# A change to a kernel

A Trainium2 kernel in Tile. Each change is traced through the code before it is run; then its result is given, and at the end why.

## The inputs

From the reference program:

~~~python
kernel_name = 'mk_gnn_ffn_d4_gnn_r8_32a928'
~~~

The reference program's inputs, by name, type and shape:

~~~text
x: float32 [256, 768]
src: int32 [4096]
dst: int32 [4096]
edge_type_3: int32 [4096]
L0_gnn_query_embs: float32 [8, 64, 768]
L0_gnn_W_rel1: float32 [3, 768, 768]
L0_gnn_W_root1: float32 [768, 768]
L0_gnn_b1: float32 [768]
L0_gnn_W_rel2: float32 [3, 768, 768]
L0_gnn_W_root2: float32 [768, 768]
L0_gnn_b2: float32 [768]
L0_gnn_Wg: float32 [768, 1536]
L0_gnn_bg: float32 [768]
L0_gnn_Wq: float32 [768, 1536]
L0_gnn_bq: float32 [768]
L0_ffn_g1: float32 [768]
L0_ffn_b1: float32 [768]
L0_ffn_g2: float32 [768]
L0_ffn_b2: float32 [768]
L0_ffn_Wr: float32 [768]
L0_ffn_br: float32 []
L0_ffn_Wq: float32 [768, 768]
L0_ffn_bq: float32 [768]
L0_ffn_Wk: float32 [768, 768]
L0_ffn_bk: float32 [768]
L0_ffn_Wv: float32 [768, 768]
L0_ffn_bv: float32 [768]
L0_ffn_Wo: float32 [768, 768]
L0_ffn_bo: float32 [768]
L0_ffn_Wm: float32 [768, 768]
L0_ffn_bm: float32 [768]
L0_ffn_W1: float32 [768, 384]
L0_ffn_bf1: float32 [384]
L0_ffn_W2: float32 [384, 768]
L0_ffn_bf2: float32 [768]
L1_gnn_W1: float32 [768, 1024]
L1_gnn_a_src1: float32 [4, 256]
L1_gnn_a_dst1: float32 [4, 256]
L1_gnn_b1: float32 [1024]
L1_gnn_g1: float32 [1024]
L1_gnn_be1: float32 [1024]
L1_gnn_Wr1: float32 [768, 1024]
L1_gnn_br1: float32 [1024]
L1_gnn_W2: float32 [1024, 768]
L1_gnn_a_src2: float32 [1, 768]
L1_gnn_a_dst2: float32 [1, 768]
L1_gnn_b2: float32 [768]
L1_gnn_g2: float32 [768]
L1_gnn_be2: float32 [768]
L1_gnn_Wr2: float32 [1024, 768]
L1_gnn_br2: float32 [768]
L1_ffn_Wr: float32 [8, 768]
L1_ffn_Wi: float32 [8, 384, 768]
L1_ffn_bi: float32 [8, 384]
L1_ffn_Wo: float32 [8, 768, 384]
L1_ffn_bo: float32 [8, 768]
L2_gnn_W1: float32 [1024, 768]
L2_gnn_att_src1: float32 [8, 128]
L2_gnn_att_dst1: float32 [8, 128]
L2_gnn_b1: float32 [1024]
L2_gnn_W2: float32 [768, 1024]
L2_gnn_att_src2: float32 [1, 768]
L2_gnn_att_dst2: float32 [1, 768]
L2_gnn_b2: float32 [768]
L2_ffn_gate_w: float32 [8, 768]
L2_ffn_gate_b: float32 [8]
L2_ffn_W1: float32 [8, 768, 768]
L2_ffn_B1: float32 [8, 768]
L2_ffn_W3: float32 [8, 768, 768]
L2_ffn_B3: float32 [8, 768]
L2_ffn_W2: float32 [8, 384, 768]
L2_ffn_B2: float32 [8, 768]
L2_ffn_Ws1: float32 [768, 768]
L2_ffn_Bs1: float32 [768]
L2_ffn_Ws3: float32 [768, 768]
L2_ffn_Bs3: float32 [768]
L2_ffn_Ws2: float32 [384, 768]
L2_ffn_Bs2: float32 [768]
L3_gnn_W: float32 [64, 64]
L3_gnn_attn_l: float32 [1, 12, 64]
L3_gnn_attn_r: float32 [1, 12, 64]
L3_gnn_W_res: float32 [64, 64]
L3_ffn_W_qkv: float32 [2304, 768]
L3_ffn_b_qkv: float32 [2304]
L3_ffn_W_gate: float32 [8, 768]
L3_ffn_b_gate: float32 [8]
L3_ffn_A: float32 [8, 16, 768]
L3_ffn_B_lora: float32 [8, 2304, 16]
L3_ffn_W_proj: float32 [768, 768]
L3_ffn_b_proj: float32 [768]
~~~

## The kernel

This version passes the check below. Parts that the changes do not touch are left out, as marked.

~~~python
from contextlib import ExitStack
import concourse.bass as bass
import concourse.tile as tile
from concourse import mybir
from concourse._compat import with_exitstack
from concourse.masks import make_identity
F32 = mybir.dt.float32
BF16 = mybir.dt.bfloat16
F16 = mybir.dt.float16
I32 = mybir.dt.int32
AF = mybir.ActivationFunctionType
OP = mybir.AluOpType
# ... lines 13 to 15 left out
P = 128
N = 256
NC = 2
D = 768
KD = D // P
NE = 4096
NREL = 3
NB, LQ = 8, 64
# ... lines 24 to 35 left out
COL_AT = {}
# ... lines 37 to 41 left out
SMALL_AT = {}
# ... lines 43 to 47 left out
def graph_ffn_stack_kernel(ctx: ExitStack, tc: tile.TileContext, a: dict, out: bass.AP):
# ... lines 49 to 55 left out
    def one_bank(tag, name):
        return psum.tile([P, 512], F32, tag=tag, name=name, bufs=2 if tag == "al" else 1)
# ... lines 58 to 77 left out
    pin = tc.keep_in_program_order
    def mm_t(ps, w, lo, xT, kcs, start=True, stop=True, fixed=False):
# ... lines 80 to 100 left out
    def col(name, i):
        at = COL_AT[name] + i
# ... lines 103 to 163 left out
        ps = bank("ps_router")
# ... lines 165 to 171 left out
    def attention(pool, qT, kT, v, ctxT):
# ... lines 173 to 192 left out
        def mix(hp, pr):
            pt = pool.tile([P, 2, NC, N], F32, tag="at_pt", name="at_pt", bufs=2)
            for j in range(2):
                ps = bank("ps_pt").rearrange("p (k n) -> p k n", k=NC)
                for k in range(NC):
                    for c in range(NC):
                        nc.tensor.transpose(ps[:, k, c * P:(c + 1) * P], pr[:, j, c, k * P:(k + 1) * P], ident)
                (nc.vector.tensor_copy if j == 0 else nc.scalar.copy)(pt[:, j, :, :], ps)
            ps = bank("ps_ctx")[:, :N]
            for k in range(NC):
                for j in range(2):
                    h = 2 * hp + j
                    nc.tensor.matmul(ps[j * 64:(j + 1) * 64, :], v[:, k, h * 64:(h + 1) * 64], pt[:, j, k, :],
                                     start=k == 0, stop=k == NC - 1)
            nc.scalar.copy(ctxT[:, hp, :], ps)
        ahead = [weigh(0), weigh(1)]
        for hp in range(KD):
            mix(hp, ahead.pop(0))
            if hp + 2 < KD:
                ahead.append(weigh(hp + 2))
    def dots(pool, a2, xl, c, H, C, ws, heads):
        for h in heads:
            for w, r in enumerate(ws):
# ... lines 216 to 218 left out
    def gat(pool, xl, H, C, a2, cnt, neg, clamp, post, by_pair, ready=None, spread=None, fill=None, depth=6):
        heads = range(0, H, 2)
        units = [(h, d) for h in heads for d in range(NC)] if by_pair else [(h, d) for d in range(NC) for h in heads]
        w, half = min(2, H), H * C // 2
        wide = min(C, half)
        spreads, zs, rs, pts, tps, accs, due = {}, {}, {}, {}, {}, {}, []
        def source(h, d):
            if h in spreads:
                return
            if ready is not None:
                ready(h)
            spreads[h] = ps = one_bank("al", "ps_row").rearrange("p (k n) -> p k n", k=2)
            if spread is not None:
# ... lines 232 to 237 left out
        def summed(h, d):
            zs[h, d] = z = pool.tile([P, 2, N], F32, tag="gat_z", name="gat_z", bufs=depth)
            for j in range(w):
                pin(nc.scalar.activation(z[:, j, :], spreads[h][:, j, :], AF.Identity, bias=a2[:, 1, d, h + j:h + j + 1]))
        def leaky(h, d):
            z = zs[h, d]
            pin(nc.vector.scalar_tensor_tensor(z[:, :w], z[:, :w], 0.2, z[:, :w], op0=OP.mult, op1=OP.max))
        def least(h, d):
            z = zs[h, d]
# ... lines 247 to 251 left out
        def exps(h, d, m):
            for j in range(w):
                pin(nc.scalar.activation(zs[h, d][:, j, :], zs[h, d][:, j, :], AF.Exp, bias=m[:, j:j + 1], scale=-1.0))
        def counted(h, d):
            if d not in rs:
                rs[d] = st([P, H], f"gat_s{H}")
            z = zs[h, d]
# ... lines 259 to 261 left out
        def turn(h, d):
            tps[h, d] = ps = one_bank("sd" if units.index((h, d)) % 2 else "qy", "ps_pt").rearrange(
                "p (h s n) -> p h s n", h=2, s=NC)
            for j in range(w):
                for s in range(NC):
                    pin(nc.tensor.transpose(ps[:, j, s, :], zs[h, d][:, j, s * P:(s + 1) * P], ident))
        def keep(h, d):
            pts[h, d] = pt = pool.tile([P, 2, NC, P], F32, tag="gat_pt", name="gat_pt", bufs=3)
            pin(nc.scalar.copy(pt[:, :w], tps[h, d][:, :w]))
        def mix(h, d):
            if d not in accs:
                accs[d] = acc2("gat_acc")
            for lo in range(h * C, (h + w) * C, wide):
                i, at, j = lo // half, lo % half, lo // C - h
                for s in range(NC):
                    pin(nc.tensor.matmul(accs[d][:, i, at:at + wide], pts[h, d][:, j, s, :], xl[:, s, lo:lo + wide],
                                         start=s == 0, stop=s == NC - 1))
            if by_pair and (h + w) % (H // 2) == 0:
                due.append((d, range(h + w - H // 2, h + w)))
            elif not by_pair and h + w == H:
                due.append((d, range(H)))
# ... lines 283 to 288 left out
        for t in range(-3, n + 3):
# ... lines 290 to 306 left out
            if fill is not None:
                fill()
            if 0 <= t - 2 < n:
                mix(*units[t - 2])
        for args in due:
            settle(*args)
    def scaled(dst, acc, r, C, H, hs, d, plus):
        half = H * C // 2
        if H == 1:
            pin(nc.vector.scalar_tensor_tensor(halves(dst[:, d, :]), acc[:, :, :half], r, halves(plus), op0=OP.mult, op1=OP.add))
            return
        for h in hs:
            i, at, s = h * C // half, h * C % half, slice(h * C, (h + 1) * C)
            pin(nc.vector.scalar_tensor_tensor(dst[:, d, s], acc[:, i, at:at + C], r[:, h:h + 1], plus[:, s],
                                               op0=OP.mult, op1=OP.add))
    def products(w, xT, kcs, m, put):
        h = m // 2
        for c in range(NC):
            acc = acc2("side_acc")
            for i in range(2):
                for k in range(kcs):
                    pin(nc.tensor.matmul(acc[:, i, :h], xT[:, k, c * P:(c + 1) * P], w(k, i * h, (i + 1) * h),
                                         start=k == 0, stop=k == kcs - 1))
                    yield
            put(c, acc[:, :, :h])
    held = ctx.enter_context(tc.tile_pool(name="keep", bufs=1, space=bass.MemoryType.DRAM))
    def bias_store(pool, name, n, w):
        at, m = COL_AT[name], w * 8 * n
        ps = bank("ps_b")
        nc.tensor.transpose(ps[:m, :P], cols[:, at:at + m], ident)
        turned = pool.tile([m, P], F32, name=f"b_turned{n}")
        nc.vector.tensor_copy(turned, ps[:m, :P])
        stored = held.tile([m, P], F32, name=f"{name}_stored")
        nc.gpsimd.dma_start(stored, turned)
        return stored
    def bias_load(pool, out, stored, n, w):
# ... lines 343 to 345 left out
        for g in range(3):
            for i in range(w):
                nc.gpsimd.dma_start(full[g * 32:g * 32 + 8, i, :].rearrange("e (i f) -> e i f", i=n),
                                    stored[i * 8 * n:(i + 1) * 8 * n, :].rearrange("(e i) f -> e i f", e=8))
# ... lines 350 to 358 left out
    relT = rel_ctx.enter_context(tc.tile_pool(name="relp", bufs=1)).tile([P, NC, NREL, N], F32, name="relT")
    kept = held.tile([P, NC, N], F32, name="kept")
    dram = rel_ctx.enter_context(tc.tile_pool(name="dram", bufs=2, space=bass.MemoryType.DRAM))
    with tc.tile_pool(name="g0", bufs=1) as g0, tc.tile_pool(name="g0t", bufs=2) as g0t, \
            tc.tile_pool(name="g0s", bufs=3) as g0s, tc.tile_pool(name="g0w", bufs=5) as g0w:
        def wtile(name, shape):
            n = shape[0] * shape[1]
            return g0w.tile([P, 2048], F32, tag="z", name=name)[:, :n].rearrange("p (a b) -> p a b", a=shape[0])
        def feature_tile(name):
            return g0t.tile([P, KD, N], F32, tag="t", name=name)
        xn = wtile("xn", (NC, D))
        hT = feature_tile("xT")
        ahead = [spread_of(x, D, c) for c in range(NC)]
        for c in range(NC):
            norm(x, xn, D, c, spread=ahead[c])
            turn_chunk(xn, hT, KD, c)
        def z_of(w, hT, z, c, i, fixed=False):
            ps = acc2("ps_z")[:, 0, :384] if fixed else bank("ps_z")[:, :384]
            for k in range(KD):
                mm = nc.tensor.matmul(ps, hT[:, k, c * P:(c + 1) * P], w(k, i * 384, (i + 1) * 384),
                                      start=k == 0, stop=k == KD - 1)
                if fixed:
                    pin(mm)
            nc.scalar.copy(z[:, c, i * 384:(i + 1) * 384], ps)
        ws = [load_w(a["L0_gnn_W_rel1"][r], "w_rel") for r in range(NREL)]
# ... lines 384 to 390 left out
        zs = [wtile("z", (NC, D)) for _ in range(NREL)]
        pieces = [(r, c, i) for r in range(NREL) for c in range(NC) for i in range(2)]
        with tc.tile_pool(name="graph", bufs=1) as gp, tc.tile_pool(name="onehot", bufs=5) as oh:
            iota_i = gp.tile([P, NREL * N], I32, name="iota_i")
            nc.gpsimd.iota(iota_i, pattern=[[1, NREL * N]], base=0, channel_multiplier=0)
# ... lines 396 to 402 left out
            iota_h = gp.tile([P, NREL * N], F16, name="iota_h")
            nc.vector.tensor_copy(iota_h, iota_i)
            stored = {n: bias_store(gp, n, m, w) for n, m, w in (("L2_ffn_B1", 6, 2), ("L1_ffn_bi", 3, 1))}
            accs = [acc2(f"cnt_acc{s}") for s in range(NC)]
            last = NE // P - 1
            for e in range(NE // P):
                src1 = oh.tile([P, N], BF16, name="src1")
                nc.vector.tensor_scalar(src1, iota_h[:, :N], idf[:, 0, e:e + 1], None, op0=OP.is_equal)
                key1 = oh.tile([P, NREL * N], BF16, name="key1")
                nc.vector.tensor_scalar(key1, iota_h, key[:, e:e + 1], None, op0=OP.is_equal)
                for s in range(NC):
                    for i in range(2):
                        nc.tensor.matmul(accs[s][:, i, :384], src1[:, s * P:(s + 1) * P], key1[:, i * 384:(i + 1) * 384],
                                         start=e == 0, stop=e == last)
                if e % 4 == 3:
                    r, c, i = pieces.pop(0)
                    z_of(ws[r], hT, zs[r], c, i)
            for s in range(NC):
                nc.vector.tensor_copy(halves(relT[:, s, :, :].rearrange("p r n -> p (r n)")), accs[s][:, :, :384])
# ... lines 422 to 424 left out
            for i in range(2):
                for s in range(NC):
                    nc.tensor.matmul(deg[:, i, :384], ones,
                                     relT[:, s, :, :].rearrange("p r n -> p (r n)")[:, i * 384:(i + 1) * 384],
                                     start=s == 0, stop=s == NC - 1)
            allT = gp.tile([P, NC, N], F32, name="allT")
            nc.vector.tensor_tensor(allT, relT[:, :, 0, :], relT[:, :, 1, :], OP.add)
            nc.vector.tensor_tensor(allT, allT, relT[:, :, 2, :], OP.add)
            rdeg = gp.tile([P, NREL, N], F32, name="rdeg")
            nc.vector.tensor_scalar(halves(rdeg.rearrange("p r n -> p (r n)")), deg[:, :, :384], 1.0, None, op0=OP.max)
            nc.vector.reciprocal(rdeg, rdeg)
            for s in range(NC):
                nc.vector.tensor_tensor(relT[:, s, :, :], relT[:, s, :, :], rdeg, OP.mult)
            for r, c, i in pieces:
                z_of(ws[r], hT, zs[r], c, i)
# ... lines 440 to 461 left out
        steps, pending = [0], []
        def later(n, *fns):
            pending.append((steps[0] + n, fns))
        def flush():
            due = [e for e in pending if e[0] <= steps[0]]
            pending[:] = [e for e in pending if e[0] > steps[0]]
            for _, fns in sorted(due, key=lambda e: e[0]):
                for fn in fns:
                    fn()
        def split3(ps, name, then):
            t = g0s.tile([P, 576], F32, tag="stg", name=name)
            parts = t.bitcast(BF16).rearrange("p (s d) -> p s d", s=3)
            later(0, lambda: pin(nc.scalar.copy(parts[:, 0, :], ps)))
            later(1, lambda: pin(nc.vector.tensor_tensor(ps, ps, parts[:, 0, :], OP.subtract)))
            later(6, lambda: pin(nc.scalar.copy(parts[:, 1, :], ps)))
            later(7, lambda: pin(nc.vector.tensor_tensor(parts[:, 2, :], ps, parts[:, 1, :], OP.subtract)))
            later(7, lambda: then(parts))
        def q_terms(w, c, i):
            fs = slice(i * 384, (i + 1) * 384)
            ps = side_bank("ps_qg")[:, :384]
            for k in range(KD):
                pin(nc.tensor.matmul(ps, qT[:, k, c * P:(c + 1) * P], w(k, i * 384, (i + 1) * 384),
                                     start=k == 0, stop=k == KD - 1))
                if k < KD - 1:
                    yield
# ... lines 487 to 494 left out
            yield
        def node_terms(w, hT, c, i):
            fs = slice(i * 384, (i + 1) * 384)
            ps = side_bank("ps_hg")[:, :384]
            for k in range(KD):
                pin(nc.tensor.matmul(ps, hT[:, k, c * P:(c + 1) * P], w(k, i * 384, (i + 1) * 384),
                                     start=k == 0, stop=k == KD - 1))
                if k < KD - 1:
                    yield
            def place(parts):
                rows = dram.tile([P, 3, 384], BF16, tag="rows", name="hg_rows")
# ... lines 506 to 515 left out
                        nc.sync.dma_start(gb[64 + s * 16:80 + s * 16, u, c * 4 + j0:(c + 1) * 4, fs], v[u, s][:, j0:, :])
            split3(ps, "hg", place)
            yield
        al_ps = {}
        def alpha_nodes(w, hT, c):
            al_ps[c] = [one_bank("al", "ps_alpha")[:, :384] for _ in range(2)]
            for i in range(2):
                for k in range(KD):
# ... lines 524 to 535 stand in the diff
                    pin(nc.tensor.matmul(al_ps[c][i], qiT[:, f, c * P:(c + 1) * P], w(f, i * 384, (i + 1) * 384),
                                         start=False, stop=f == KD - 1))
                    yield
        def blend(hT, qiT, nT, qy, c):
            cs = slice(c * P, (c + 1) * P)
            als = []
            def take():
# ... lines 543 to 549 stand in the diff
                at = 256 if c == 0 or t != 1 else 0
                th = qy[:, at:at + 256].rearrange("p (k n) -> p k n", k=2)
                old, new = hT[:, ks, cs], nT[:, ks, cs]
                sg = []
                def turn_up(t=t, th=th, ks=ks, sg=sg):
                    tag = "sd" if c == 0 or t == 0 else "al"
                    sg.append(one_bank(tag, "ps_blend")[:, :256].rearrange("p (k n) -> p k n", k=2))
                    for k in range(2):
                        o = t * 2 + k
                        pin(nc.tensor.transpose(sg[0][:, k, :], als[o // 3][:, (o % 3) * P:(o % 3 + 1) * P], ident))
                    pin(nc.scalar.activation(th, qiT[:, ks, cs], AF.Tanh))
                def weigh(t=t, th=th, old=old, new=new, sg=sg):
                    pin(nc.vector.tensor_tensor(new, th, old, OP.subtract))
# ... lines 563 to 571 stand in the diff
            return iter(())
        def residual(hT, c):
            while c == 0 and pending:
                yield
            for t in range(2):
                yield from pause(6)
                ps = one_bank("sd", "ps_h")[:, :384]
                for k in range(3):
                    pin(nc.tensor.transpose(ps[:, k * P:(k + 1) * P], hT[:, t * 3 + k, c * P:(c + 1) * P], ident))
                xs = x[:, c, t * 384:(t + 1) * 384]
                pin(nc.vector.tensor_tensor(xs, ps, xs, OP.add))
        def run(*gens):
            for g in gens:
                for _ in g:
                    steps[0] += 100
                    flush()
                steps[0] += 100
                flush()
# ... lines 590 to 597 stand in the diff
            gT = feature_tile("gT")
            for o in range(KD):
                ps = bank("ps_rgcn")[:, :N]
# ... lines 601 to 608 stand in the diff
            wb = load_w(a["L0_gnn_WqBT"], "w_qb")
            qiT = g0.tile([P, KD, N], F32, tag="qiT", name="qiT")
            nT = feature_tile("nT")
# ... lines 612 to 617 stand in the diff
                                 lambda: q_terms(w_gb, 2, 0), lambda: q_terms(w_gb, 3, 0),
# ... lines 619 to 625 stand in the diff
                beside = chained(lambda: node_terms(w_ga, gT, 1, 1), lambda: pause(10), lambda: alpha_nodes(wa, gT, 0),
                                 lambda: alpha_gates(wb, qiT, 0), lambda: blend(gT, qiT, nT, qy, 0),
                                 lambda: pause(3), lambda: alpha_nodes(wa, gT, 1), lambda: alpha_gates(wb, qiT, 1))
            def form(b, f):
                fs = slice(f * P, (f + 1) * P)
                g = wtile("gate", (NPB, LQ))
                for u in range(2):
                    acc = acc2("gate_acc")
                    for i in range(2):
                        pin(nc.tensor.matmul(acc[:, i, :], ga[:, b, fs], sela, start=True, stop=False))
# ... lines 636 to 641 stand in the diff
                return g
            def total(b, f, g):
                pin(nc.vector.tensor_reduce(qiT[:, f, b * NPB:(b + 1) * NPB], g, AX.X, OP.add))
                summed[b, f] = steps[0]
            half = NB // 2
            units = [(b, f) for b in range(half) for f in range(KD)]
            units += [(b, f) for f in range(KD) for b in range(half, NB)]
            waiting, before = [], None
            for n, (b, f) in enumerate(units):
                q = qT[:, f, b * LQ:(b + 1) * LQ]
                if n % 3 == 2:
                    at = (n // 3) % 4 * LQ
                    q_ps = qy[:, at:at + LQ]
                    pin(nc.scalar.copy(q_ps, q))
                g = form(b, f)
                if n % 3 != 2:
                    pin(nc.gpsimd.tensor_tensor(g, g, q[:, None, :].to_broadcast([P, NPB, LQ]), OP.mult))
                    waiting.append((b, f, g))
                    continue
                late, waiting = waiting, []
                if before is not None:
                    total(*before)
                total(*late[0])
                pin(nc.vector.tensor_tensor(g, g, q_ps[:, None, :].to_broadcast([P, NPB, LQ]), OP.mult))
# ... lines 666 to 680 stand in the diff
            blend(gT, qiT, nT, qy, 1)
# ... lines 682 to 688 stand in the diff
                run(residual(hT, 0), residual(hT, 1))
        gate_ctx.close()
    rel_ctx.close()
    rows = ctx.enter_context(tc.tile_pool(name="rows", bufs=5))
    masks = ctx.enter_context(tc.tile_pool(name="masks", bufs=1))
    cnt = masks.tile([P, NC, N], F32, name="cnt")
    nc.sync.dma_start(cnt, kept)
    neg = masks.tile([P, NC, N], F32, name="neg")
    cnt1 = masks.tile([P, NC, N], F32, name="cnt1")
    neg1 = masks.tile([P, NC, N], F32, name="neg1")
    def wide(name):
        return masks.tile([P, 2048], F32, tag="wide", name=name)
    def normed():
        return wide("xn")[:, :NC * D].rearrange("p (c d) -> p c d", c=NC)
# ... lines 703 to 707 left out
    with tc.tile_pool(name="f0", bufs=4) as f0, tc.tile_pool(name="f0t", bufs=5) as f0t, \
            tc.tile_pool(name="f0a", bufs=3) as f0a:
# ... lines 710 to 715 left out
        nT = tr("nT")
# ... lines 717 to 719 left out
        ahead = [spread_of(hs, D, c) for c in range(NC)]
        for c in range(NC):
            norm(hs, nrm, D, c, g_row, b_row, ahead[c])
            turn_chunk(nrm, nT, KD, c)
        before = f0a.tile([P, NC, N], F32, name="before", bufs=1)
# ... lines 725 to 728 left out
        ps = bank("ps_score")[:, :N]
        for k in range(KD):
            nc.tensor.matmul(ps, col("L0_ffn_Wr", k).to_broadcast([P, P]), nT[:, k, :], start=k == 0, stop=k == KD - 1)
        sc = f0a.tile([P, N], F32, name="sc", bufs=1)
        at = SMALL_AT["L0_ffn_br"]
        nc.scalar.activation(sc, ps, AF.Sigmoid, bias=smalls[:, at:at + 1])
# ... lines 735 to 755 left out
        ps = bank("ps_pool")
# ... lines 757 to 763 left out
        for dst, wn in ((aT, "L0_ffn_Wq"), (kT, "L0_ffn_Wk")):
            w = load_w(a[wn], "w_qk")
            for o in range(KD):
                ps = bank("ps_qk")[:, :N]
                mm_t(ps, w, o * P, nT, KD)
                if dst is aT:
# ... lines 770 to 775 left out
        for c in range(NC):
            acc = acc2("v_acc")
            mm_n(acc, w, nT, KD, c, D)
# ... lines 779 to 787 left out
        for f in range(KD):
            nc.vector.scalar_tensor_tensor(mT[:, f, :], sc, pooled[:, f:f + 1], nT[:, f, :], op0=OP.mult, op1=OP.add)
# ... lines 790 to 830 left out
    def plan(tiles):
        base, room, jump, more = [0] * 8, [0] * 8, [0] * 8, []
        for u, parts in enumerate(tiles):
            at = u * P
            for r, first, n in parts:
                if first == 0:
                    base[r] = at
                assert base[r] + first == at
                room[r] += n
                at += n
        for r in range(8):
            if room[r] < min(N, 2 * N // (r + 1)):
                jump[r] = (len(tiles) + len(more)) * P - room[r] - base[r]
                more.append(r)
        return base, room, jump, more
# ... lines 846 to 848 left out
        ps = bank("ps_pos")
# ... lines 850 to 875 left out
    def dispatch(pool, plan_t, mask, before, total, is_r):
# ... lines 877 to 902 left out
        places = tmp([P, NC, 2], "places")
        nc.vector.tensor_scalar(places[:, :, 0], ends[:, :, 0], 8192.0, None, op0=OP.add)
        nc.vector.tensor_scalar(places[:, :, 1], ends[:, :, 1], -8192.0, None, op0=OP.add)
        def rest(cw, first, n):
# ... lines 907 to 912 left out
            nc.vector.tensor_scalar(rel, places, float(first * P), None, op0=OP.subtract)
            mix = neg1.rearrange("p c (j n) -> p c j n", j=2)
            mixT = [cnt1[:, u, :] for u in range(n)]
            for u in range(n):
                for c in range(NC):
                    for j in range(2):
                        nc.vector.tensor_scalar(mix[:, c, j, :], count_up[:, u * P:(u + 1) * P], rel[:, c, j:j + 1],
                                                weights[:, c, j:j + 1], op0=OP.is_equal, op1=OP.mult)
                nc.vector.tensor_tensor(mix[:, :, 0, :], mix[:, :, 0, :], mix[:, :, 1, :], OP.add)
                ps = bank("ps_mix")[:, :N]
                for c in range(NC):
                    nc.tensor.transpose(ps[:, c * P:(c + 1) * P], mix[:, c, 0, :], ident)
                nc.scalar.copy(mixT[u], ps)
            kept = tmp([P, NC, 2], "row_kept")
            nc.vector.tensor_scalar(kept, rel, 0.0, None, op0=OP.is_lt)
            nc.vector.scalar_tensor_tensor(kept, rel, float(n * P), kept, op0=OP.is_ge, op1=OP.add)
            nc.vector.tensor_tensor(weights, weights, kept, OP.mult)
            rows = tmp([P, NC, 2], "rows", I32)
            nc.vector.tensor_tensor(rows, places, kept, OP.mult)
            return rows, weights, mixT
        is_e = tmp([72, 8], "is_e", BF16)
        t = tmp([72, 8, 8], "is_e8")
        nc.vector.tensor_tensor(t, is_r[:72], sel[:, None, :].to_broadcast([72, 8, 8]), OP.mult)
# ... lines 936 to 943 stand in the diff
                                        op0=OP.add, op1=OP.is_equal)
        ps = bank("ps_slot")
        for u in range(n):
            for q in range(4):
                pin(nc.tensor.matmul(ps[:, u:u + 1], hot[:, q, u * P:(u + 1) * P], token[:, q // 2:q // 2 + 1],
                                     start=q == 0, stop=q == 3))
        slots = pool.tile([P, n], I32, name=name)
        nc.vector.tensor_copy(slots, ps[:, :n])
        return slots
    def down_t(acc, gT, w, c, cwT, b):
        for i in range(2):
            for k in range(3):
                pin(nc.tensor.matmul(acc[:, i, :384], gT[:, k, c * P:(c + 1) * P], w(k, i * 384, (i + 1) * 384),
# ... lines 957 to 961 left out
    def tile_t(pool, xg, name):
        t = pool.tile([P, KD, P], F32, name=name)
        for k in range(0, KD, 3):
# ... lines 965 to 967 left out
            nc.scalar.copy(t[:, k:k + 3, :], ps)
        return t
    def first_rows(pool, places, name):
        at = pool.tile([P, NC, P], F32, name="first_at")
        for c in range(NC):
            nc.vector.tensor_scalar(at[:, c, :], count_up[:, :P], places[:, c, 0:1], None, op0=OP.is_equal)
            nc.vector.scalar_tensor_tensor(at[:, c, :], count_up[:, :P], places[:, c, 1:2], at[:, c, :],
                                           op0=OP.is_equal, op1=OP.add)
        t = pool.tile([P, KD, P], F32, name=name)
        for k in range(0, KD, 3):
            ps = bank("ps_xg")[:, :384].rearrange("p (k n) -> p k n", k=3)
            for j in range(3):
                for c in range(NC):
                    pin(nc.tensor.matmul(ps[:, j, :], xn[:, c, (k + j) * P:(k + j + 1) * P], at[:, c, :],
                                         start=c == 0, stop=c == NC - 1))
            nc.scalar.copy(t[:, k:k + 3, :], ps)
        return t
    def by_parts(ps, parts, xT, k, ws, lo, hi, start, stop):
        at = 0
        for r, _, n in parts:
            pin(nc.tensor.matmul(ps[at:at + n, :], xT[:, k, at:at + n], ws[r](k, lo, hi), start=start, stop=stop))
            at += n
    def down_tile(gT, ws, parts, y):
        for i in range(2):
            ps = bank("ps_y")[:, :384]
            for k in range(3):
                by_parts(ps, parts, gT, k, ws, i * 384, (i + 1) * 384, k == 0, k == 2)
            nc.scalar.copy(y[:, i * 384:(i + 1) * 384], ps)
# ... lines 996 to 1017 left out
    def pick(pool, is_e, parts):
        t = pool.tile([72, P], BF16, name="own")
        at = 0
        for r, _, n in parts:
            nc.vector.tensor_copy(t[:, at:at + n], is_e[:, r:r + 1].to_broadcast([72, n]))
            at += n
        return t
    def turned(pool, g):
        gT = pool.tile([P, 3, P], F32, name="g_turned")
        ps = bank("ps_g")[:, :384].rearrange("p (k n) -> p k n", k=3)
        for k in range(3):
            pin(nc.tensor.transpose(ps[:, k, :], g[:, k * P:(k + 1) * P], ident))
        nc.scalar.copy(gT, ps)
        return gT
    def finish(pool, to, gT, ws, parts):
        y = pool.tile([P, D], F32, tag="y", name="y")
        down_tile(gT, ws, parts, y)
        if to is not None:
            nc.scalar.dma_start(to, y)
        return y
    def nth(who, r):
        return nc.values_load(who[0:1, r:r + 1], [SP], min_val=0, max_val=7, **UNCHECKED)
# ... lines 1040 to 1047 stand in the diff
                    return
                loaded[key] = load()
                keys.append(key)
                at[0] += 1
        def done(*keys):
            freed.update(keys)
            pump()
        return loaded, pump, done
    TILES1 = [[(0, 0, 128)], [(0, 128, 64), (7, 0, 64)], *[[(r, 0, 128)] for r in range(1, 5)], [(5, 0, 64), (6, 0, 64)]]
    TILES2 = [[(0, 0, 128)], [(0, 128, 64), (7, 0, 64)], [(1, 0, 128)], [(3, 0, 64), (4, 0, 64)], [(2, 0, 128)],
              [(5, 0, 64), (6, 0, 64)]]
    MIXED = (2, 1)
    plans = [moe.tile([P, 3, 8], F32, name=f"plan{i}") for i in range(2)]
    results = [held.tile([len(t) + len(plan(t)[3]), P, D], F32, name=f"ys{i}") for i, t in enumerate((TILES1, TILES2))]
# ... lines 1062 to 1066 left out
    def constants(pool):
        zero = pool.tile([P, D], F32, name="zero")
        nc.gpsimd.memset(zero, 0.0)
        for i, tiles in enumerate((TILES1, TILES2)):
            more = results[i][len(tiles) - MIXED[i]:]
            nc.gpsimd.dma_start(more.rearrange("u p d -> p u d"), zero[:, None, :].to_broadcast([P, more.shape[0], D]))
# ... lines 1073 to 1093 left out
    with tc.tile_pool(name="g1", bufs=1) as g1, tc.tile_pool(name="g1a", bufs=2) as g1a:
        hc = 1024
        split = bias_load(g1, bi, stored["L1_ffn_bi"], 3, 1)
# ... lines 1097 to 1107 left out
        for c in range(NC):
            acc = acc2("xl_acc")
            mm_n(acc, w, h0T, KD, c, hc)
            for i in range(2):
                nc.scalar.copy(xl[:, c, i * 512:(i + 1) * 512], acc[:, i, :])
# ... lines 1113 to 1117 left out
        def put(c, acc):
            nc.scalar.copy(halves(r1[:, c, :]), acc)
            nc.gpsimd.tensor_tensor(r1[:, c, :], r1[:, c, :], br1, OP.add)
        side = products(wr, h0T, KD, hc, put)
        for _ in range(3):
            next(side)
        def fill():
            next(side, None)
        def post(d, hs, acc, rs):
            scaled(h1, acc, rs, 256, 4, hs, d, b1)
        gat(g1a, xl, 4, 256, a2, cnt1, neg1, OP.add, post, False, fill=fill, depth=5,
            ready=lambda h: dots(g1a, a2, xl, 1, 4, 256, (asrc, adst), (h, h + 1)))
        for _ in side:
            pass
        h1T = g1.tile([P, 8, N], F32, name="h1T")
        ahead = [spread_of(h1, hc, c) for c in range(NC)]
# ... lines 1134 to 1137 left out
        for c in range(NC):
            norm(h1, h1, hc, c, g_row, b_row, ahead[c])
            nc.vector.scalar_tensor_tensor(h1[:, c, :], h1[:, c, :], 0.0, r1[:, c, :], op0=OP.max, op1=OP.add)
        for c in range(NC):
# ... lines 1142 to 1144 left out
            nc.scalar.copy(halves(xl2[:, c, :]), acc[:, :, :384])
# ... lines 1146 to 1153 left out
        def put(c, acc):
            nc.vector.tensor_tensor(halves(x[:, c, :]), acc, halves(x[:, c, :]), OP.add)
        side = products(wr, h1T, 8, D, put)
        for _ in range(5):
            next(side)
        def fill():
            for _ in range(2):
                next(side, None)
# ... lines 1162 to 1165 left out
        gat(g1a, xl2, 1, D, a2, cnt1, neg1, OP.add, post, False, fill=fill, depth=5,
            ready=lambda h: dots(g1a, a2, xl2, 1, 1, D, (asrc, adst), (0,)))
        for _ in side:
# ... lines 1169 to 1177 left out
        ps = bank("ps_cw")
# ... lines 1179 to 1182 left out
    with tc.tile_pool(name="f1", bufs=1) as f1, tc.tile_pool(name="f1a", bufs=2) as f1a:
        table = held.tile([N, D], F32, name="table1")
        nc.gpsimd.dma_start(table.rearrange("(c p) d -> p c d", p=P), xn)
        xT = f1.tile([P, KD, N], F32, name="xT2")
        for c in range(NC):
            turn_chunk(xn, xT, KD, c)
        bo = f1.tile([8, D], F32, name="bo1")
        nc.gpsimd.dma_start(bo, a["L1_ffn_bo"])
        cw = router(xT, a["L1_ffn_WrT"])
        mask = rank_mask(cw, 8, 2, "mask8")
        before, total, is_r, who = ranked(f1, mask)
        def load(r, kind, pool=wpool, *ring):
            if kind == "wi":
                index[r] = nth(who, r)
            return load_piece(pool, a["L1_ffn_WiT" if kind == "wi" else "L1_ffn_WoT"][index[r]], kind, *ring)
# ... lines 1198 to 1203 stand in the diff
            return f1a.tile([P, D], F32, tag="rows", name=name, bufs=4)
        ys = results[0]
        def take(index):
            xg = gathered("xg")
            take_rows(xg, table, index)
            return xg
        def views(parts, kind):
            return {r: (lambda k, lo, hi, t=loaded[r, kind]: t[:, k, lo:hi]) for r, _, _ in parts}
        def up(xgT, parts, own):
            ps = acc2("up_acc")[:, 0, :384]
            pin(nc.tensor.matmul(ps, own, bi[:, 0, :], start=True, stop=False))
            ws = views(parts, "wi")
            for k in range(KD):
                by_parts(ps, parts, xgT, k, ws, 0, 384, False, k == KD - 1)
            g = f1a.tile([P, 384], F32, name="g1")
            nc.scalar.activation(g, ps, AF.Gelu)
            return g
        last_use = {}
        for u, parts in enumerate(TILES1):
            for r, _, _ in parts:
# ... lines 1224 to 1233 stand in the diff
                    loaded[r, kind] = load(r, kind, f1a, "more", 2)
# ... lines 1235 to 1243 stand in the diff
        cwT = weights_t(f1, cw, 8, "cwT1")
        end = len(TILES1) - 1
        last = None
        for u, parts in enumerate(TILES1):
            now = xgT
            if u < end:
                xg = take(slots1[:, u:u + 1])
            if u == 0:
                rows1, w1s, mixT = rest(cw, end - 1, 2)
            g = up(now, parts, pick(f1a, is_e, parts))
# ... lines 1254 to 1256 left out
            if last is not None:
                gT = turned(f1a, last)
            if u < end:
                xgT = tile_t(f1a, xg, "xgT")
            if last is not None:
                y = finish(f1a, ys[u - 1] if u < end else None, gT, views(TILES1[u - 1], "wo"), TILES1[u - 1])
                free(u - 1, "wo")
            last = g
        gT = turned(f1a, last)
# ... lines 1266 to 1273 left out
        xn = end_tiles(accs, finish(f1a, None, gT, views(parts, "wo"), parts), mixT[1])
    with tc.tile_pool(name="g2", bufs=1) as g2, tc.tile_pool(name="g2a", bufs=2) as g2a:
        hc = 1024
        split = bias_load(g2, b13, stored["L2_ffn_B1"], 6, 2)
# ... lines 1278 to 1284 left out
        for c in range(NC):
            acc = acc2("xl3_acc")
            mm_n(acc, w, xT, KD, c, hc)
            for i in range(2):
                nc.scalar.copy(xl[:, c, i * 512:(i + 1) * 512], acc[:, i, :])
# ... lines 1290 to 1306 left out
        for c in range(NC):
            acc = acc2("xl4_acc")
            mm_n(acc, w, h1T, 8, c, D)
            nc.scalar.copy(halves(xl2[:, c, :]), acc[:, :, :384])
# ... lines 1311 to 1326 left out
    def rows_of_heads():
        for i, n in enumerate(("L3_gnn_attn_l", "L3_gnn_attn_r")):
            r = row(n)
            for j in range(2):
                js = slice(j * 64, (j + 1) * 64)
                t = wide("of_row")[:, :KD * 64].rearrange("p (k o) -> p k o", k=KD)
                nc.vector.tensor_tensor(t[js], r.rearrange("p (k j o) -> p j k o", k=KD, j=2)[js, j], heads3[js, :, js], OP.mult)
                nc.vector.tensor_reduce(heads3[js, :, P + 2 * i + j], t[js], AX.X, OP.add)
    with tc.tile_pool(name="f2", bufs=1) as f2, tc.tile_pool(name="f2a", bufs=2) as f2a:
# ... lines 1336 to 1344 left out
        def up(o, w1, w3, xT, n, b1, b3, gT, between):
            p1, p3 = (bank(f"ps_e{i}")[:, :2 * n].rearrange("p (k n) -> p k n", k=2) for i in range(2))
            for ps, w in ((p1, w1), (p3, w3)):
                for j in range(2):
                    mm_t(ps[:, j, :], w, j * 384 + o * P, xT, KD, fixed=True)
                if ps is p1 and between is not None:
# ... lines 1351 to 1361 left out
            nc.vector.scalar_tensor_tensor(gT[:, o, :], h[:, 1, :], 1.0, h[:, 0, :], op0=OP.add, op1=OP.mult)
            nc.vector.tensor_tensor(gT[:, o, :], gT[:, o, :], sgm, OP.mult)
        ws = [load_w(a[n], "w_s") for n in ("L2_ffn_Ws1", "L2_ffn_Ws3")]
        gs = f2.tile([P, 3, N], F32, name="gs")
        def up_shared(o, between=None):
            up(o, *ws, xT, N, lambda i: col("L2_ffn_Bs1", i), lambda i: col("L2_ffn_Bs3", i), gs, between)
        softmax8(cw)
        normalize8(cw)
        at = SMALL_AT["L2_ffn_gate_b"]
        s8 = st([P, NC, 8], "s8")
        nc.vector.tensor_tensor(s8, cw, smalls[:, None, at:at + 8].to_broadcast([P, NC, 8]), OP.add)
        sg = st([P, NC, 4], "sg")
        nc.vector.tensor_reduce(sg, s8.rearrange("p c (g j) -> p c g j", g=4), AX.X, OP.add)
        gm = rank_mask(sg, 4, 2, "mask4")
# ... lines 1376 to 1386 left out
        who, places, is_e, over, rest = found[3:]
        index = {}
        def load(r, kind, ring=None):
# ... lines 1390 to 1398 left out
            if ring is not None:
                return load_piece(f2a, src, "w_down", "down", DOWN)
            return load_piece(wpool, src, "w_e")
        DOWN, pieces = 3, []
        for parts in TILES2:
            for kind in ("10", "11", "30", "31", "2"):
                for r, first, _ in parts:
                    if first == 0:
                        pieces.append(((r, kind), *(("d", DOWN) if kind == "2" else ("w", RING)),
                                       lambda r=r, kind=kind: load(r, kind)))
        pieces.append((("s", "2"), "w", RING, lambda: load("s", "2")))
        loaded, pump, done = stream(pieces, ["s0", "s1", "s2", "s3"])
        more = plan(TILES2)[3]
# ... lines 1412 to 1419 left out
        for u, parts in enumerate(TILES2):
            for r, _, _ in parts:
                last_use[r] = u
        def free(u, kind):
            done(*[(r, kind) for r, _, _ in TILES2[u] if last_use[r] == u])
        def views(parts, kind):
            if kind == "2":
                return {r: (lambda k, lo, hi, t=loaded[r, kind]: t[:, k, lo:hi]) for r, _, _ in parts}
            return {r: (lambda k, lo, hi, r=r: loaded[r, f"{kind}{k // 3}"][:, k % 3, lo:hi]) for r, _, _ in parts}
        def up_tile(acc, xgT, parts, n, own, ks, u=None):
# ... lines 1430 to 1432 left out
            ws = views(parts, "13"[n])
            for k in ks:
                for i in range(2):
                    by_parts(acc[:, i, :384], parts, xgT, k, ws, i * 384, (i + 1) * 384, False, k == KD - 1)
                if k % 3 == 2 and u is not None:
# ... lines 1438 to 1447 left out
        def first_factor(acc):
            h = f2a.tile([P, 2, 384], F32, tag="h2", name="h2")
            nc.scalar.copy(h, acc[:, :, :384])
            return h
        count = nc.values_load(over[0:1, 0:1], min_val=0, max_val=1, **UNCHECKED)
        with tc.If(count > 0, preferred_fallthrough_block=False):
            slots = find(f2, places, len(TILES2) * P, len(more), "slots2_more")
            for j, r in enumerate(more):
# ... lines 1456 to 1458 left out
                xgT = tile_t(f2a, take(slots[:, j:j + 1]), "xgT")
                for n in range(2):
                    acc = acc2("more_acc")
                    for h in range(2):
                        loaded[r, f"{'13'[n]}{h}"] = load(r, f"{'13'[n]}{h}", f2a)
                        up_tile(acc, xgT, parts, n, own, range(h * 3, h * 3 + 3))
                    if n == 0:
                        h2 = first_factor(acc)
                loaded[r, "2"] = load(r, "2")
                finish(f2a, ys[len(TILES2) + j], turned(f2a, gated(acc, h2)), views(parts, "2"), parts)
            index.clear()
        pump()
        up_shared(1)
        slots2 = find(f2, places, 0, len(TILES2), "slots2")
# ... lines 1473 to 1479 left out
        xgT = tile_t(f2a, xg, "xgT")
        last = None
        res3 = cnt1[:, 1, :P]
        for u, parts in enumerate(TILES2):
# ... lines 1484 to 1489 left out
            own, now = pick(f2a, is_e, parts), xgT
# ... lines 1491 to 1495 left out
            if last is not None:
                gT = turned(f2a, last)
            if u < end:
                xgT = tile_t(f2a, xg, "xgT")
            acc = acc2("up3_acc")
            up_tile(acc, now, parts, 1, own, range(3), u)
            if last is not None:
                finish(f2a, ys[u - 1], gT, views(TILES2[u - 1], "2"), TILES2[u - 1])
                free(u - 1, "2")
            up_tile(acc, now, parts, 1, own, range(3, 6), u)
            last = gated(acc, h)
# ... lines 1507 to 1509 left out
        for c in range(NC):
            accs.append(acc2("moe2_acc"))
            down_t(accs[c], gs, ws2, c, cwT, b2)
            if c == 0:
                gT = turned(f2a, last)
        xn = end_tiles(accs, finish(f2a, None, gT, views(parts, "2"), parts), mixT[0])
    with tc.tile_pool(name="g3", bufs=1) as g3, tc.tile_pool(name="g3a", bufs=2) as g3a:
# ... lines 1517 to 1522 left out
        def heads_of(c):
# ... lines 1524 to 1531 left out
            pin(nc.scalar.copy(ft[:, c, :].rearrange("p (i k f) -> p i k f", i=2, k=3), v[:, :, :, :P]))
        def residual_of(c):
# ... lines 1534 to 1537 left out
            pin(nc.scalar.copy(halves(res[:, c, :]), acc[:, :, :384]))
        heads_of(0)
        pieces = [(heads_of, 1), (residual_of, 0), (residual_of, 1)]
        def spread(h, w, ps):
# ... lines 1542 to 1544 left out
            for _ in range(2 if pieces else 0):
                if pieces:
                    of, c = pieces.pop(0)
# ... lines 1548 to 1558 left out
    with tc.tile_pool(name="f3", bufs=1) as f3, tc.tile_pool(name="f3a", bufs=3) as f3a:
# ... lines 1560 to 1562 left out
        wa = load_w(a["L3_ffn_AT"], "w_a")
# ... lines 1564 to 1566 left out
        at = SMALL_AT["L3_ffn_b_gate"]
        nc.vector.tensor_tensor(cw, cw, smalls[:, None, at:at + 8].to_broadcast([P, NC, 8]), OP.add)
# ... lines 1569 to 1574 left out
        ps = bank("ps_ad").rearrange("p (c n) -> p c n", c=4)
        for c in range(NC):
            for k in range(KD):
                nc.tensor.matmul(ps[:, c, :], xT[:, k, c * P:(c + 1) * P], wa(k, 0, P), start=k == 0, stop=k == KD - 1)
# ... lines 1579 to 1583 left out
        ps = bank("ps_adT")[:, :N]
# ... lines 1585 to 1679 left out
~~~

## The check

Each version is built for the chip and then run in the instruction-level simulator with its race detector on. The run must end, and the outputs must be finite and agree with the reference within bounds. A version can fail by a data race, a semaphore race, a deadlock, NaN or inf, wrong values, a read of memory that it has not written, or a refusal by the build. The simulator fills memory that was never written with NaN and refuses most reads of bytes that still belong to an earlier tile. Tile gives a tile its slot at its first write; tiles of one tag take their slots in the order in which the code first writes them, while other ready work may be reordered; a deadlock over slots is found when the kernel is built.

## Change 1, to the kernel above

~~~diff
--- before.py
+++ after.py
@@ -524,12 +524,31 @@
                     pin(nc.tensor.matmul(al_ps[c][i], hT[:, k, c * P:(c + 1) * P], w(k, i * 384, (i + 1) * 384),
                                          start=k == 0, stop=False))
                     yield
+        blended = set()
+        def z_beside(w, hT, c, i, put):
+            ps = one_bank("sd", "ps_z")[:, :384]
+            for k in range(KD):
+                while (c, k // 2) not in blended:
+                    yield
+                pin(nc.tensor.matmul(ps, hT[:, k, c * P:(c + 1) * P], w(k, i * 384, (i + 1) * 384),
+                                     start=k == 0, stop=k == KD - 1))
+                if k == KD - 1:
+                    later(1, lambda: put(i, ps))
+                yield
+        def put_here(z):
+            return lambda i, ps: pin(nc.scalar.copy(z[:, i * 3:(i + 1) * 3, :], ps.rearrange("p (o n) -> p o n", o=3)))
+        def put_away(stored):
+            def put(i, ps):
+                t = g0s.tile([P, 576], F32, tag="stg", name="z_half")[:, :384]
+                pin(nc.scalar.copy(t, ps))
+                nc.sync.dma_start(stored[i], t)
+            return put
         summed = {}
         def pause(n):
             for _ in range(n):
                 yield
-        def alpha_gates(w, qiT, c):
-            for f in range(KD):
+        def alpha_gates(w, qiT, c, first=0, last=KD):
+            for f in range(first, last):
                 while not all((b, f) in summed and steps[0] >= summed[b, f] + 5 for b in range(c * 4, c * 4 + 4)):
                     yield
                 for i in range(2):
@@ -543,7 +562,7 @@
                 for i in range(2):
                     als.append(g0s.tile([P, 576], F32, tag="stg", name="al")[:, :384])
                     pin(nc.scalar.copy(als[i], al_ps[c][i]))
-            first, gap = (3, 9) if c == 0 else (2, 1)
+            first, gap = ((2, 3) if layer == 0 else (3, 9)) if c == 0 else (2, 0)
             later(1, take)
             for t in range(3):
                 ks = slice(t * 2, t * 2 + 2)
@@ -563,9 +582,10 @@
                     for k in range(2):
                         pin(nc.scalar.activation(sg[0][:, k, :], sg[0][:, k, :], AF.Sigmoid,
                                                  bias=col("L0_gnn_bq", t * 2 + k)))
-                def mix(th=th, old=old, new=new, sg=sg):
+                def mix(th=th, old=old, new=new, sg=sg, t=t):
                     pin(nc.vector.tensor_tensor(th, sg[0], new, OP.mult))
                     pin(nc.vector.tensor_tensor(new, th, old, OP.add))
+                    blended.add((c, t))
                 later(first + gap * t, turn_up)
                 later(first + gap * t + (c == 0), weigh)
                 later(first + gap * t + 2 * (c == 0), mix)
@@ -590,8 +610,10 @@
         def chained(*makers):
             for make in makers:
                 yield from make()
+        z0 = None
         for layer in range(2):
             summed.clear()
+            blended.clear()
             bias = ("L0_gnn_b1", "L0_gnn_b2")[layer]
             if layer == 0:
                 run(q_terms(w_gb, 0, 0), q_terms(w_gb, 0, 1))
@@ -601,8 +623,8 @@
                 mm_t(ps, w_root, o * P, hT, KD, stop=False)
                 for r in range(NREL):
                     for s in range(NC):
-                        nc.tensor.matmul(ps, zs[r][:, s, o * P:(o + 1) * P], relT[:, s, r, :],
-                                         start=False, stop=r == NREL - 1 and s == NC - 1)
+                        z = zs[r][:, s, o * P:(o + 1) * P] if z0 is None or r or s else z0[:, o, :]
+                        nc.tensor.matmul(ps, z, relT[:, s, r, :], start=False, stop=r == NREL - 1 and s == NC - 1)
                 nc.scalar.activation(gT[:, o, :], ps, AF.Relu, bias=col(bias, o))
             run(node_terms(w_ga, gT, 0, 0), node_terms(w_ga, gT, 0, 1))
             wa = load_w(a["L0_gnn_WqAT"], "w_qa")
@@ -612,6 +634,7 @@
             qy = one_bank("qy", "ps_qy")
             if layer == 0:
                 ws = [load_w(a["L0_gnn_W_rel2"][r], "w_rel") for r in range(NREL)]
+                z0, z1 = qiT[:, :, :P], dram.tile([2, P, 384], F32, tag="z1", name="z1", bufs=1)
                 run(q_terms(w_gb, 1, 0))
                 side[0] = 0
                 beside = chained(lambda: q_terms(w_gb, 1, 1), lambda: node_terms(w_ga, gT, 1, 0),
@@ -619,7 +642,11 @@
                                  lambda: node_terms(w_ga, gT, 1, 1), lambda: q_terms(w_gb, 2, 1),
                                  lambda: q_terms(w_gb, 3, 1), lambda: pause(2), lambda: alpha_nodes(wa, gT, 0),
                                  lambda: alpha_gates(wb, qiT, 0), lambda: blend(gT, qiT, nT, qy, 0),
-                                 lambda: pause(3), lambda: alpha_nodes(wa, gT, 1), lambda: alpha_gates(wb, qiT, 1))
+                                 lambda: pause(3), lambda: alpha_nodes(wa, gT, 1),
+                                 lambda: z_beside(ws[0], nT, 0, 0, put_here(z0)), lambda: alpha_gates(wb, qiT, 1, 0, 1),
+                                 lambda: z_beside(ws[0], nT, 0, 1, put_here(z0)), lambda: alpha_gates(wb, qiT, 1, 1, 2),
+                                 lambda: z_beside(ws[1], nT, 0, 0, put_away(z1)), lambda: alpha_gates(wb, qiT, 1, 2, 3),
+                                 lambda: z_beside(ws[1], nT, 0, 1, put_away(z1)), lambda: alpha_gates(wb, qiT, 1, 3))
             else:
                 run(node_terms(w_ga, gT, 1, 0))
                 side[0] = 0
@@ -636,6 +663,8 @@
                         pin(nc.tensor.matmul(acc[:, i, :], gb[0:112, u, b, fs], selb[0:112, i], start=False, stop=True))
                     steps[0] += 1
                     next(beside, None)
+                    if layer == 0 and u and n >= half * KD + 6:
+                        next(beside, None)
                     flush()
                     pin(nc.scalar.activation(g[:, u * 16:(u + 1) * 16, :].rearrange("p n l -> p (n l)"),
                                              acc.rearrange("p a n -> p (a n)"), AF.Sigmoid, bias=bg[:, f:f + 1]))
@@ -666,15 +695,19 @@
                 total(b, f, g)
                 before = late[1]
             total(*before)
+            hT, more = nT, []
+            if layer == 0:
+                zs = [wtile("z", (NC, D)) for _ in range(NREL)]
+                for i in range(2):
+                    nc.sync.dma_start(zs[1][:, 0, i * 384:(i + 1) * 384], z1[i])
+                more = [(2, 0, 1)] + [(r, 1, i) for r in range(NREL) for i in range(2)]
+                z_of(ws[2], hT, zs[2], 0, 0, True)
             for _ in beside:
                 steps[0] += 1
                 flush()
-            hT, more = nT, []
             if layer == 0:
                 w_root = load_w(a["L0_gnn_W_root2"], "w_root")
                 w_ga = load_w(a["L0_gnn_WgAT"], "w_ga")
-                zs = [wtile("z", (NC, D)) for _ in range(NREL)]
-                more = [(r, c, i) for c in range(NC) for r in range(NREL) for i in range(2)]
             while pending:
                 steps[0] += 1
                 flush()
@@ -682,7 +715,7 @@
             while pending or more:
                 steps[0] += 1
                 flush()
-                if more:
+                if more and not pending:
                     r, c, i = more.pop(0)
                     z_of(ws[r], hT, zs[r], c, i, True)
             if layer == 1:
@@ -936,8 +969,8 @@
         with nc.allow_low_precision("sums of one 1 and seven 0"):
             nc.vector.tensor_reduce(is_e, t, AX.X, OP.add)
         return places, is_e, over, rest
-    def find(pool, places, first, n, name, home=None):
-        hot = (wide("hot") if home is None else home).bitcast(BF16).rearrange("p (q m) -> p q m", q=4)[:, :, :n * P]
+    def find(pool, places, first, n, name):
+        hot = wide("hot").bitcast(BF16).rearrange("p (q m) -> p q m", q=4)[:, :, :n * P]
         for c in range(NC):
             for j in range(2):
                 nc.vector.tensor_scalar(hot[:, c * 2 + j, :], count_up[:, :n * P], float(first), places[:, c, j:j + 1],
@@ -1040,8 +1073,8 @@
     def stream(pieces, held_by_others):
         loaded, freed, rings, at = {}, set(), {"w": [None] * (RING - len(held_by_others)) + held_by_others}, [0]
         freed.add(None)
-        def pump():
-            while at[0] < len(pieces):
+        def pump(upto=None):
+            while at[0] < len(pieces if upto is None else pieces[:upto]):
                 key, ring, bufs, load = pieces[at[0]]
                 keys = rings.setdefault(ring, [])
                 if len(keys) >= bufs and keys[len(keys) - bufs] not in freed:
@@ -1198,6 +1231,7 @@
         index = {}
         loaded, pump, done = stream([((r, kind), "w", RING, lambda r=r, kind=kind: load(r, kind)) for parts in TILES1
                                      for kind in ("wi", "wo") for r, first, _ in parts if first == 0], [])
+        pump(4)
         places, is_e, over, rest = dispatch(f1, plans[0], mask, before, total, is_r)
         more = plan(TILES1)[3]
         def gathered(name):
@@ -1224,10 +1258,12 @@
                 last_use[r] = u
         def free(u, kind):
             done(*[(r, kind) for r, _, _ in TILES1[u] if last_use[r] == u])
+        xgT = first_rows(f1, places, "first_xgT")
+        slots1 = find(f1, places, P, len(TILES1) - 1, "slots1")
         count = nc.values_load(over[0:1, 0:1], min_val=0, max_val=1, **UNCHECKED)
+        ahead = dict(loaded)
         with tc.If(count > 0, preferred_fallthrough_block=False):
-            slots = find(f1, places, len(TILES1) * P, len(more), "slots1_more",
-                         f1a.tile([P, 2048], F32, name="hot_more", bufs=1))
+            slots = find(f1, places, len(TILES1) * P, len(more), "slots1_more")
             for j, r in enumerate(more):
                 parts = [(r, 0, P)]
                 for kind in ("wi", "wo"):
@@ -1235,9 +1271,8 @@
                 g = up(tile_t(f1a, take(slots[:, j:j + 1]), "xgT"), parts, pick(f1a, is_e, parts))
                 finish(f1a, ys[len(TILES1) + j], turned(f1a, g), views(parts, "wo"), parts)
             index.clear()
+        loaded.update(ahead)
         pump()
-        xgT = first_rows(f1, places, "first_xgT")
-        slots1 = find(f1, places, P, len(TILES1) - 1, "slots1")
         softmax8(cw)
         nc.vector.tensor_tensor(cw, cw, mask, OP.mult)
         normalize8(cw)
~~~

### Trace

1. The diff, hunk by hunk.
 - `z_beside`: six accumulating matmuls into an "sd" bank, then `later(1, lambda: put(i, ps))`. `put_here` writes `z0`; `put_away` goes through an "stg" tile into DRAM `z1`. `alpha_gates` gains `first`/`last`.
 - `blend`: layer 0, c=0 uses `(2, 3)`; c=1 uses gap 0; `mix` adds to `blended`.
 - RGCN sum: takes `z0[:, o, :]` for r=0, s=0 in layer 1.
 - Layer 0: `z0 = qiT[:, :, :P]`, `z1` a DRAM tile [2, P, 384]; four `z_beside` are placed among the gates of c=1.
 - `form`: a second `next(beside, None)` for u=1 and n >= 30.
 - After the units: `zs` tiles, two DMAs out of `z1`, and `z_of(ws[2], ...)`, now before the loop that drains `beside`.
 - `more` runs only with nothing pending.
 - `find` loses `home`; `pump(upto)`; `pump(4)`; `first_rows` and `slots1` move before the If; `loaded` is restored after it.

2. Layout of `z0`. `put_here` writes `z[:, i * 3:(i + 1) * 3, :]` from a [P, 384] bank viewed as three 128-column blocks, so feature o*128+n lands at `z0[:, o, n]`. The layer-1 matmul takes `z0[:, o, :]` as its 128 stationary columns, the same shape as `zs[0][:, 0, o*P:(o+1)*P]`. Could the write destroy a needed `qiT`? Columns 0..127 belong to b=0..3; their readers are the gates of c=0 and the Tanh in `turn_up`. The put needs k=5, which needs (0, 2) in `blended`, added after all three Tanh calls. The layer-1 `qiT` tile is created after the RGCN loop has read `z0`. Layout and lifetime hold.

3. Yields in the layer-0 chain. Each `q_terms` and `node_terms` gives 5 + 1 = 6 in the printed lines (the eight lines hidden in `q_terms` precede its last `yield`). Seven of them give 42. `pause(2)` gives 44, `alpha_nodes` 12 more: 56. `alpha_gates` c=0 gives 2 per f: 68, if it never waits. `blend` returns `iter(())`: none. `pause(3)`: 71. `alpha_nodes` c=1: 83.

4. Does the c=0 gate wait? Unit m is totalled at m+2, m+4 or m for m%3 = 0, 1, 2. The latest is m=22 (b=3, f=4), at n=26, relative step 54; the gate needs step 59. Its first yield, 57, comes at step 57 with f=0, whose latest sum is at n=20. f=4 comes at yield 65, step 64. No waiting yields.

5. Steps against nexts. `form` adds one step per u, so n ends at step 2(n+1). Nexts by the end of n are 2(n+1) up to n=29, which is 60, then three per unit: 60 + 3(n-29). Blend starts in next 69, n=32, step 66. `turn_up` falls at 68, 71, 74 and `mix` at 70, 73, 76.

6. Does "sd" cycle? The first `z_beside` begins at next 84: n=37, the second next of u=1, step 76. All three `turn_up` calls have been written by then, so no older "sd" tile has its first write after this one. The `mix` of t=2 is emitted in the flush of step 76, just after the k=0 matmul, and still reads the old "sd" bank. The matmul awaits that release; the mix needs only the Sigmoid of step 75 and `new`, nothing from that matmul. With per-engine pinning there is no cycle; the definition of `keep_in_program_order` is not printed, so a global ordering stays a small unknown.

7. The four `z_beside` and the gates between them.
 - z(ws[0], i=0): nexts 84..89; k=4 at 88 follows the mix of step 76. Put scheduled at step 80, due 81.
 - gate f=0: 90, 91. z(ws[0], i=1): 92..97; 92 is at step 82, after the first put.
 - gate f=1: 98, 99. z(ws[1], i=0): 100..105, ending at step 90; put due 91, before the next "sd" matmul.
 - gate f=2: 106, 107. Its latest sum is unit 34 at n=38, step 78, so step 83 suffices and step 91 is past it.
 - z(ws[1], i=1): 108..113.

8. When does that last put run? The final unit is n=47: u=0 takes next 112 at step 95; u=1 takes 113 and 114, both at step 96. Next 113 issues k=5 and calls `later(1, lambda: put(i, ps))` with `steps[0]` = 96, so it is due at 97. The flush of that step runs only entries with `e[0] <= steps[0]`, that is 96. The put of i=1 stays in `pending` when the unit loop ends.

9. What follows? `total(*before)` does not flush. Then the code issues `nc.sync.dma_start(zs[1][:, 0, i * 384:(i + 1) * 384], z1[i])` for i=0 and 1. No `steps[0] += 1; flush()` stands between; the first is in `for _ in beside:`, after these DMAs and after `z_of(ws[2], ...)`. So the read of `z1[1]` is traced before `nc.sync.dma_start(stored[i], t)` for i=1.

10. Could dependency tracking repair this? Tile takes dependencies from the order in which accesses are traced: the later write is ordered after the earlier read. The first half of `z1` was written at step 91, but `z1[1]` is a fresh half that nothing has written. `zs[1][:, 0, 384:768]` receives unwritten bytes. The layer-1 matmuls for r=1, s=0, o=3..5 then consume them.

11. How tight is the count? The margin is one step, so an extra hidden yield makes it worse, and one yield fewer moves k=5 to next 112, step 95, with the put due at 96 and flushed in time. Each printed generator was counted from its own `yield` lines, and the hidden part of `q_terms` can only add yields.

12. Remaining places. `put_away` copies PSUM to SBUF on ScalarE and then DMAs from SBUF, legal since DMA has no PSUM route, as the Trainium skill's PSUM page says. `pump(4)` loads (0, wi), (0, wo), (7, wi), (7, wo): each `wo` finds its `index[r]`, and the clear comes after whole pairs. `loaded.update(ahead)` puts back keys that the If overwrote. `first_rows` reads `xn` before `find` takes "wide", the same order as before.

13. Weighing. The "sd" handover closes unless pinning is global. The fault met first is the read of `z1[1]` before its write, fixed by trace order on every schedule. It should show as a read of memory never written, with NaN in the layer-1 sums as its alternative face. The forecast is a failure of that kind, with the one-step margin as the doubt.

Verdict before the run: it reads memory that it has not written, or goes out of bounds (chance of passing: 22 in 100).

### Result

The version produced NaN or inf.

~~~text
NonfiniteError: z1_809 has 49152 nan elements, 100%
~~~

## Trying a fix

Steps 8 to 10 found this fault. The 49152 elements of `z1_809` are 128 * 384, one half of `z1`, all NaN: the read of `z1[1]` traced ahead of its put. The repair must place the reads after every pending put.

~~~diff
--- before.py
+++ after.py
@@ -699,6 +699,4 @@
             if layer == 0:
                 zs = [wtile("z", (NC, D)) for _ in range(NREL)]
-                for i in range(2):
-                    nc.sync.dma_start(zs[1][:, 0, i * 384:(i + 1) * 384], z1[i])
                 more = [(2, 0, 1)] + [(r, 1, i) for r in range(NREL) for i in range(2)]
                 z_of(ws[2], hT, zs[2], 0, 0, True)
@@ -712,4 +710,7 @@
                 steps[0] += 1
                 flush()
+            if layer == 0:
+                for i in range(2):
+                    nc.sync.dma_start(zs[1][:, 0, i * 384:(i + 1) * 384], z1[i])
             blend(gT, qiT, nT, qy, 1)
             while pending or more:
~~~

Both reads now follow the loop that exhausts `beside` and the one that empties `pending`, so both puts are traced first however many yields the chain has. `zs[2]` is now first written before `zs[1]`; the tag "z" has five slots and three of these tiles, so no slot wait should close a cycle. What remains is a fault hidden later in the kernel, such as in the moved `find` or the early `pump(4)`, which rests partly on left-out lines. Chance of passing: 82 in 100.

The patched version passed the check.

The pass confirms that nothing reads `z1` unwritten once both reads follow the loops that exhaust `beside` and empty `pending`; the patched version was not run on a chip. This cures the fault and keeps the change. It gives up the early place of the reads, of which only that of `z1[1]` was too early. Directly after the `beside` loop would also serve. No run tested `pump(4)` or the moved `find` alone.

## Why change 1 failed

The rule that decides the case comes from the code: `flush` runs only entries with `e[0] <= steps[0]`, so a put due one step later is not traced until another flush. Tile orders conflicting accesses as they are traced and cannot put a later write ahead of a read of the same bytes. Before the change there was no DRAM detour: `z_of` wrote `zs` directly, and the reads came in the next layer. A chip would be harmed: `zs[1][:, 0, 384:768]` would get whatever DRAM held.

The trace in hindsight. The failure and its cause were foreseen; the run reports the unwritten read as NaN, which step 13 allowed. Steps 8 and 9 decided it. A recount confirms 42, 56, 68, 83, next 84 at step 76, next 113 at step 96, and 114 nexts in all.

Step 13 is false in "NaN in the layer-1 sums": the message names `z1` itself. Step 11 is false in "an extra hidden yield makes it worse" for a single one: k=5 would move to next 114, still at step 96, with the put still due at 97.

Step 6's doubt about a global ordering is settled by the patched version, which leaves the chain and its counts alone. There the k=0 matmul of the first `z_beside` is still traced just before the mix of t=2, and that order passed. Step 3 rested partly on left-out lines in `q_terms`, which the failing result fits.

To carry over. When a change defers a write through a step counter and reads the result after the loop, make sure that a flush at or past the due step precedes the read. Either place the read after the loops that exhaust the generator and empty the pending list, or count the generator's yields to the last trip.
